# A change to a kernel

A Trainium2 kernel in raw Bass. Each change is traced through the code before it is run; then its result is given, and at the end why.

## The inputs

From the reference program:

~~~python
kernel_name = 'mk_macaron_d1_jaxref_r4_fb0402'
_drawn_inputs = setup_inputs
def setup_inputs(seed: int=0):
    np.random.seed(seed)
    _w = jnp.asarray
    def _L0_attn_setup():
        import jax, jax.numpy as jnp
        import numpy as np
        DIM_EMB = 256
        NUM_HEADS = 16
        DIM_HEAD = DIM_EMB // NUM_HEADS
        key = jax.random.key(seed)
        k1, k2, k3 = jax.random.split(key, 3)
        x = jax.random.normal(k1, (4, 512, DIM_EMB), dtype=jnp.float32)
        w_qkv = jax.random.normal(k2, (3 * NUM_HEADS * DIM_HEAD, DIM_EMB), dtype=jnp.float32) * DIM_EMB ** (-0.5)
        w_out = jax.random.normal(k3, (DIM_EMB, NUM_HEADS * DIM_HEAD), dtype=jnp.float32) * (NUM_HEADS * DIM_HEAD) ** (-0.5)
        return {'x': x, 'w_qkv': w_qkv, 'w_out': w_out}
    _L0_attn_in = _L0_attn_setup()
    def _L0_ffn_setup():
        import jax, jax.numpy as jnp
        import numpy as np
        BLOCK = 16
        _GRID = jnp.array([0.0, 0.5, 1.0, 1.5, 2.0, 3.0, 4.0, 6.0], dtype=jnp.float32)
        _MID = jnp.array([0.25, 0.75, 1.25, 1.75, 2.5, 3.5, 5.0], dtype=jnp.float32)
        def fp4_quant_dequant(x):
            shape = x.shape
            xb = x.reshape(shape[:-1] + (shape[-1] // BLOCK, BLOCK))
            scale = jnp.max(jnp.abs(xb), axis=-1, keepdims=True) / 6.0
            scale = jnp.maximum(scale, jnp.float32(1e-12))
            xn = xb / scale
            idx = jnp.searchsorted(_MID, jnp.abs(xn))
            q = _GRID[idx] * jnp.sign(xn) * scale
            return q.reshape(shape)
        def fp4_linear(x, w):
            xq = fp4_quant_dequant(x)
            wq = fp4_quant_dequant(w)
            return jnp.einsum('bsk,nk->bsn', xq, wq)
        key = jax.random.key(seed)
        k1, k2, k3, k4 = jax.random.split(key, 4)
        H, I = (256, 704)
        x = jax.random.normal(k1, (4, 1024, H), dtype=jnp.float32)
        w_gate = jax.random.normal(k2, (I, H), dtype=jnp.float32) * 0.02
        w_up = jax.random.normal(k3, (I, H), dtype=jnp.float32) * 0.02
        w_down = jax.random.normal(k4, (H, I), dtype=jnp.float32) * 0.02
        return {'x': x, 'w_gate': w_gate, 'w_up': w_up, 'w_down': w_down}
    _L0_ffn_in = _L0_ffn_setup()
    _d = {'L0_attn_x': _L0_attn_in['x'], 'L0_attn_w_qkv': _L0_attn_in['w_qkv'], 'L0_attn_w_out': _L0_attn_in['w_out'], 'L0_ffn_w_gate': _L0_ffn_in['w_gate'], 'L0_ffn_w_up': _L0_ffn_in['w_up'], 'L0_ffn_w_down': _L0_ffn_in['w_down']}
    _x0 = _d['L0_attn_x']
    _d['L0_attn_x'] = jax.random.normal(jax.random.fold_in(jax.random.key(seed), 1), (4, 2048, 256), dtype=_x0.dtype)
    del _x0
    return _d
def setup_inputs(seed=0):
    import zlib
    import numpy as np
    out = dict(_drawn_inputs(seed))
    spreads = {}
    factors = {}
    for name, (base, spread) in spreads.items():
        noise = np.random.default_rng([zlib.crc32(name.encode()), seed]).standard_normal(out[name].shape)
        drawn = base * np.exp(spread * noise) if base else spread * noise
        out[name] = jnp.asarray(drawn.astype(out[name].dtype))
    for name, factor in factors.items():
        out[name] = (out[name] * factor).astype(out[name].dtype)
    return out
~~~

## The kernel

This version passes the check below. Parts that the changes do not touch are left out, as marked.

~~~python
from contextlib import ExitStack
import numpy as np
import concourse.bass as bass
from concourse import mybir
ALU = mybir.AluOpType
ACT = mybir.ActivationFunctionType
AX = mybir.AxisListType
F32 = mybir.dt.float32
BF16 = mybir.dt.bfloat16
I32 = mybir.dt.int32
P = 128
D = 256
I = 704
H = 16
DH = 16
B, S = 4, 2048
KT = S // P
NT = B * KT
KD = D // P
BLK = 16
HW = I // 2
EVEN = I // P
PAIR = 2 * I // P
HALF_ROWS = I - EVEN * P
EPS = 1e-5
CHUNK = 4
FIRST = KT // 2
EXPONENT = 0x7F800000
ROUNDER = 1.5 * 2.0**22
UNIT = 2.0**22
SHRINK = 1.0 + 2.0**-22
TINY = 1e-12
def blocks_of(ap):
    return ap.rearrange("p (b k) -> p b k", k=BLK)
def spread(scale, width):
    return scale.unsqueeze(2).broadcast_to([P, width // BLK, BLK])
def staged(eng, step, n, back, ahead, unroll=2):
    lo = -(-(back + 2) // unroll) * unroll
    hi = lo + (n - ahead - lo) // unroll * unroll
# ... lines 40 to 55 left out
def load_head(sp, m, Q, K, n, loaded, lo=0, hi=LOADS):
# ... lines 57 to 73 left out
def store_head(sp, m, g):
    n, h = g // GROUP, g % GROUP
    rows = m.group(n)
    for c in range(4):
        sp.dma_start(rows[h * DH:(h + 1) * DH, c * 512:(c + 1) * 512], m.OT[32 * c:32 * c + DH, :]).then_inc(m.out_moved, 16)
        sp.dma_start(m.denom[h * DH + 4 * c:h * DH + 4 * (c + 1), :],
                     m.OT[32 * c + DH:32 * c + DH + 1, :].rearrange("o (j q) -> o j q", q=P)).then_inc(m.out_moved, 16)
def spread_denominators(sp, m, n):
# ... lines 82 to 86 left out
    for h in range(GROUP):
        sp.dma_start(m.factor[h * DH:(h + 1) * DH, :], m.denom_home[h:h + 1, :].broadcast_to([DH, S])).then_inc(m.factor_loaded, 16)
def invert_denominators(nc, dve, m, n):
    dve.wait_ge(m.out_moved, (n + 1) * GROUP * OUT_MOVES * 16)
    nc.vector.reciprocal(m.denom[:], m.denom[:]).then_inc(m.denom_inverted, 1)
def scale_group(nc, pool, m, n):
    rows = m.group(n)
    pool.wait_ge(m.factor_loaded, (n + 1) * GROUP * 16)
    for c in range(4):
        part = rows[:, c * 512:(c + 1) * 512]
# ... lines 97 to 126 stand in the diff
            for r in range(0, 6, 4):
                n = min(4, 6 - r)
                jobs.append(([qkv_raw[:, r + j, k * P:(k + 1) * P] for j in range(n)],
                             m.w_qkvT[:, k, r * P:(r + n) * P], P))
            jobs.append(([out_raw[:, j, k * P:(k + 1) * P] for j in range(KD)], m.w_outT[:, k, :], P))
        first_quantised = len(jobs)
        for k in range(KD):
            for r in range(0, GU, 4):
# ... lines 135 to 145 stand in the diff
                def load_x(n):
                    lo, hi, loaded = m.x_pieces[n]
                    b = lo // KT
                    sp.dma_start(m.x[:, lo:hi, :], x[b].rearrange("(p k) d -> p k d", k=KT)[:, lo - b * KT:hi - b * KT, :]).then_inc(loaded, 16)
                sp.dma_start(gu3[:, 0:full, :], w_gate[0:full * P, :].rearrange("(r p) d -> p r d", p=P)).then_inc(gate_loaded, 16)
                load_x(0)
                sp.dma_start(gu3[0:half, full, :], w_gate[full * P:I, :]).then_inc(up_loaded, 16)
                sp.dma_start(gu3[half:P, full, :], w_up[0:half, :]).then_inc(up_loaded, 16)
# ... lines 154 to 164 stand in the diff
                nc.gpsimd.memset(m.ident_bf[:], 0.0).then_inc(ident_zero, 1)
                pool.wait_ge(ident_zero, 2)
                for t in (m.ident, m.ident_bf):
                    nc.gpsimd.affine_select(out=t[:], in_=t[:], compare_op=ALU.not_equal, fill=1.0, base=0,
                                            pattern=[[-1, P]], channel_multiplier=1).then_inc(ident_ready, 1)
            @block.tensor
            def _(pe):
                pe.wait_ge(ident_ready, 2)
                pe.wait_ge(proj_loaded, 32)
# ... lines 174 to 181 stand in the diff
                        last = nc.tensor.transpose(ps[0:rows, j % 8, k * P:(k + 1) * P], piece, m.ident[:])
                    last.then_inc(turned, 1)
            @block.scalar
            def _(act):
                for j, (pieces, to, rows) in enumerate(jobs):
# ... lines 187 to 189 left out
                    nc.scalar.copy(to, ps[0:rows, j % 8, 0:len(pieces) * P]).then_inc(kept, 1)
                norm.roots(act, 1, FIRST, KT)
            @block.vector
            def _(dve):
                n = [0]
                def link(ins):
                    n[0] += 1
# ... lines 197 to 206 stand in the diff
                    link(nc.vector.reciprocal(inv[:, at], inv[:, at]))
                    link(nc.vector.tensor_tensor(blocks_of(s), blocks_of(r), spread(inv[:, at], hi - lo), ALU.mult))
                    link(nc.vector.tensor_scalar(M.bitcast(I32), s.bitcast(I32), EXPONENT, None, ALU.bitwise_and))
                    link(nc.vector.tensor_scalar(M, M, 1.0, ROUNDER, ALU.max, ALU.mult))
                    link(nc.vector.tensor_tensor(s, s, M, ALU.add))
                    link(nc.vector.tensor_tensor(s, s, M, ALU.subtract))
                    nc.vector.tensor_tensor(blocks_of(r), blocks_of(s), spread(scale[:, at], hi - lo), ALU.mult).then_inc(quantised, 1)
                dve.wait_ge(gate_loaded, 16)
                largest(0, W0)
# ... lines 216 to 220 left out
                dve.wait_ge(norm.stats_in, 1)
                norm.variance(dve, 0, 0, FIRST)
                dve.wait_ge(up_loaded, 48)
# ... lines 224 to 232 stand in the diff
                    last = nc.vector.bn_stats(m.stats[:, t, :], m.x[:, t, :])
                last.then_inc(norm.stats_in, 1)
# ... lines 235 to 266 stand in the diff
        self.nc, self.m = nc, m
        self.mean, self.diff, self.var, self.root, self.corr = (home[:, k * NT:(k + 1) * NT] for k in range(5))
        self.step, self.rooted, self.done, self.stats_in = (
            ctx.enter_context(nc.semaphore(f"{n}_{tag}")) for n in ("norm_step", "rooted", "normed", "stats_in"))
    def link(self, dve, ins, n, k):
        ins.then_inc(self.step, 1)
        dve.wait_ge(self.step, n * self.ALL_STEPS + k)
    def variance(self, dve, n, lo, hi):
        nc, at = self.nc, slice(lo, hi)
# ... lines 276 to 282 left out
        self.link(dve, nc.vector.scalar_tensor_tensor(out=var, in0=diff, scalar=D / 4.0, in1=var, op0=ALU.mult, op1=ALU.add), n, 6)
        nc.vector.tensor_scalar(var, var, 1.0 / D, EPS, ALU.mult, ALU.add).then_inc(self.step, 1)
    def roots(self, act, n, lo, hi):
        act.wait_ge(self.step, n * self.ALL_STEPS + self.VAR_STEPS)
        self.nc.scalar.activation(self.root[:, lo:hi], self.var[:, lo:hi], ACT.Sqrt).then_inc(self.rooted, 1)
    def finish(self, dve, n, lo, hi):
# ... lines 289 to 296 left out
        nc.vector.tensor_tensor(self.m.shift[:, at], self.mean[:, at], rstd, ALU.mult).then_inc(self.done, 1)
class LateNorm:
    PER_STEP, START = 2, 2
    def __init__(self, nc, m, norm, second, counted, x_ready, first_rooted):
        self.nc, self.m, self.norm, self.x_ready = nc, m, norm, x_ready
        self.second, self.counted, self.first_rooted = second, counted, first_rooted
        middle = second + KT
        self.groups = {1: (second - (KT if second > KT else KT - FIRST), second, -1)}
        for n, lo, hi in ((2, second, middle), (3, middle, NT)):
            self.groups[n] = (lo, hi, self.START + (hi - 1 - second) // self.PER_STEP)
    def wait_norm(self, act, tile):
        act.wait_ge(self.norm.done, 1 + sum(tile >= lo for lo, _, _ in self.groups.values()))
    def vector(self, dve, i):
        t = self.second + (i - self.START) * self.PER_STEP
        if self.second <= t < NT:
            for k in range(t, t + self.PER_STEP):
                self.x_ready(dve, k)
                last = self.nc.vector.bn_stats(self.m.stats[:, k, :], self.m.x[:, k, :])
            last.then_inc(self.norm.stats_in, 1)
        for n, (lo, hi, last) in self.groups.items():
            if i == last and (n > 1 or not self.first_rooted):
                dve.wait_ge(self.norm.stats_in, self.counted + (hi - self.second) // self.PER_STEP)
                self.norm.variance(dve, n, lo, hi)
            if i == last + 2:
                self.norm.finish(dve, n, lo, hi)
    def scalar(self, act, i):
        if i == -1 and not self.first_rooted:
            self.norm.roots(act, 1, *self.groups[1][0:2])
        for n in (2, 3):
            lo, hi, last = self.groups[n]
            if i == last + 1:
                self.norm.roots(act, n, lo, hi)
class NormAhead:
    LO, HI = 0, 3 * KT
    def __init__(self, nc, m, norm):
        self.nc, self.m, self.norm = nc, m, norm
    def vector(self, dve, i):
        if i == NT:
            dve.wait_ge(self.norm.stats_in, self.HI)
            self.norm.variance(dve, 0, self.LO, self.HI)
        if i == NT + 1:
            self.norm.finish(dve, 0, self.LO, self.HI)
    def scalar(self, act, i):
        if i == NT + 0:
            self.norm.roots(act, 0, self.LO, self.HI)
        if i == NT + 3:
            act.wait_ge(self.norm.done, 1)
            normalise_chunk(self.nc, act, self.m, 0)
# ... lines 345 to 347 left out
        last = nc.scalar.activation(m.y[:, j, :], m.x[:, t, :], ACT.Identity, bias=m.shift[:, t:t + 1], scale=m.rstd[:, t:t + 1])
    last.then_inc(m.y_ready, 1)
def ffn_phase(nc, m, tag, out, lead=None, tail=None):
    with ExitStack() as ctx:
        def sb(name, shape, dt=F32):
            return ctx.enter_context(nc.sbuf_tensor(f"{name}_{tag}", shape, dt))
        def sem(name):
            return ctx.enter_context(nc.semaphore(f"{name}_{tag}"))
        def bank(name, shape):
            return ctx.enter_context(nc.psum_tensor(f"{name}_{tag}", shape, F32))
# ... lines 358 to 365 left out
        zT = sb("zT", [P, 2, KD * P])
# ... lines 367 to 377 left out
        ps_hT, ps_zT = ps_T[:, 0:(PAIR - EVEN) * P], ps_T[:, (PAIR - EVEN) * P:]
        ps_dn = bank("ps_dn", [P, 2, 512])
        z_ready, z_step, z_scaled = sem("z_ready"), sem("z_step"), sem("z_scaled_ready")
        z_abs, h_abs, z_round, pool_z = (sem(n) for n in ("z_abs_ready", "h_abs_ready", "z_round_step", "pool_z_step"))
        zT_turned, zT_kept = sem("zT_turned"), sem("zT_kept")
        gu_done, silu_done, h_step, hq_ready = (sem(n) for n in ("gu_done", "silu_done", "h_step", "hq_ready"))
        hT_turned, hT_kept, main_done, dn_done, x_done = (sem(n) for n in ("hT_turned", "hT_kept", "dn_main_done", "dn_done", "x_done"))
        stats_done = tail.norm.stats_in if tail is not None else sem("stats_done")
        stored = sem("stored")
        AHEAD, TURN, DOWN, UPDATE = 4, 2, 3, 4
# ... lines 388 to 395 left out
        def chunks(t):
            return range(0, EVEN) if t % 2 == 0 else range(EVEN, PAIR)
        def at(step, i):
            step(i, i % 2, lambda k: 0 <= i + k < NT)
        if lead is not None:
            lead.take_banks([ps_gu[:, c] for c in range(4)] + [ps_dn[:, c] for c in range(2)])
        with nc.Block() as block:
# ... lines 403 to 408 stand in the diff
                        if live(2):
                            act.wait_ge(z_scaled, i + 3)
                        nc.scalar.activation(z[:, q, :], m.x[:, i + 4, :], ACT.Identity,
                                             bias=m.shift[:, bass.ds(i + 4, 1)], scale=m.rstd[:, bass.ds(i + 4, 1)]).then_inc(z_ready, 1)
                    if live(2):
                        act.wait_ge(z_scaled, i + 3)
# ... lines 415 to 425 stand in the diff
                    for a in range(2 if live(0) else 0):
                        act.wait_ge(gu_done, 2 * i + a + 1)
                        if live(-1):
                            act.wait_ge(h_step, (i - 1) * H_STEPS + a + 1)
                        nc.scalar.activation(half(silu, a), gate[:, a], ACT.Silu, scale=-1.0 / SHRINK).then_inc(silu_done, 1)
                    if live(-TURN):
                        act.wait_ge(hT_turned, i - TURN + 1)
                        t = i - TURN
                        if live(-TURN - 2):
                            act.wait_ge(dn_done if t % 2 else main_done, t - 1 if t % 2 else t // 2)
                        c = chunks(t)
                        nc.scalar.copy(hT[:, c[0] * P:(c[-1] + 1) * P], ps_hT[:, 0:len(c) * P]).then_inc(hT_kept, 1)
                if lead is None:
                    for i in range(-AHEAD, 0):
                        at(step, i)
                else:
                    lead.scalar(act, lambda i: at(step, i))
                    lead.late.scalar(act, -1)
# ... lines 444 to 451 stand in the diff
            def _(dve):
                def step(i, q, live):
                    here, z3, old = live(0), live(3), live(-UPDATE)
                    def link(k):
                        dve.wait_ge(h_step, i * H_STEPS + k)
                    if z3:
                        dve.wait_ge(z_ready, i + 4)
                        nc.vector.tensor_reduce(zamax[:], blocks_of(z[:, 1 - q, :]), AX.X, ALU.max, apply_absolute_value=True).then_inc(z_step, 1)
                    if z3:
                        dve.wait_ge(z_step, (i + 3) * Z_STEPS + 1)
                        if live(1):
                            dve.wait_ge(pool_z, (i + 2) * PZ_STEPS)
                        nc.vector.tensor_scalar(zscale[:, 1 - q, :], zamax[:], SHRINK / 6.0, TINY, ALU.mult, ALU.max).then_inc(z_step, 1)
                    if z3:
                        dve.wait_ge(z_step, (i + 3) * Z_STEPS + 2)
                        nc.vector.reciprocal(zinv[:, 1 - q, :], zscale[:, 1 - q, :]).then_inc(z_step, 1)
                    if live(2):
# ... lines 469 to 471 left out
                        nc.vector.scalar_tensor_tensor(out=zr[:], in0=zA[:], scalar=ROUNDER, in1=zs[:, q, :],
                                                       op0=ALU.max, op1=ALU.add).then_inc(z_round, 1)
                    if live(-1):
                        dve.wait_ge(h_abs, i)
                        nc.vector.scalar_tensor_tensor(out=hs[:, 1 - q, :], in0=hA[:, 1 - q, :], scalar=ROUNDER, in1=hs[:, 1 - q, :],
                                                       op0=ALU.max, op1=ALU.add).then_inc(h_step, 1)
                    if live(2):
                        dve.wait_ge(z_round, (i + 2) * R_STEPS + 1)
                        nc.vector.scalar_tensor_tensor(out=zr[:], in0=zA[:], scalar=ROUNDER, in1=zr[:],
                                                       op0=ALU.max, op1=ALU.subtract).then_inc(z_round, 1)
                    if live(-1):
# ... lines 483 to 485 left out
                        nc.vector.scalar_tensor_tensor(out=hr[:], in0=hA[:, 1 - q, :], scalar=ROUNDER, in1=hs[:, 1 - q, :],
                                                       op0=ALU.max, op1=ALU.subtract).then_inc(h_step, 1)
                    for a in range(2 if here else 0):
                        dve.wait_ge(silu_done, 2 * i + a + 1)
                        nc.vector.tensor_tensor(half(h, a), up[:, a], half(silu, a), ALU.mult).then_inc(h_step, 1)
                    if old:
                        t = i - UPDATE
                        dve.wait_ge(dn_done, t + 1)
                        nc.vector.scalar_tensor_tensor(out=m.x[:, t, :], in0=ps_dn[:, t % 2, 0:D], scalar=0.5 / SHRINK**2,
                                                       in1=m.x[:, t, :], op0=ALU.mult, op1=ALU.add).then_inc(x_done, 1)
                    if here:
                        link(2)
                        nc.vector.tensor_reduce(hamax[:], blocks_of(h[:]), AX.X, ALU.max, apply_absolute_value=True).then_inc(h_step, 1)
# ... lines 499 to 501 left out
                    if here:
# ... lines 503 to 505 left out
                        nc.vector.tensor_scalar(hscale[:, q, :], hamax[:], SHRINK / 6.0, TINY, ALU.mult, ALU.max).then_inc(h_step, 1)
                    if here:
                        link(4)
                        nc.vector.reciprocal(hinv[:], hscale[:, q, :]).then_inc(h_step, 1)
                    if here:
                        link(5)
                        nc.vector.tensor_tensor(blocks_of(hs[:, q, :]), blocks_of(h[:]), spread(hinv[:], I), ALU.mult).then_inc(h_step, 1)
                if lead is None:
                    for i in range(-AHEAD, 0):
                        at(step, i)
                else:
                    lead.vector(dve, lambda i: at(step, i))
                    if lead.late is not None:
# ... lines 519 to 526 stand in the diff
            def _(pool):
                def step(i, q, live):
                    if live(4):
                        pool.wait_ge(z_step, (i + 5) * Z_STEPS)
                        nc.gpsimd.tensor_tensor(blocks_of(zs[:, q, :]), blocks_of(z[:, q, :]), spread(zinv[:, q, :], D), ALU.mult).then_inc(z_scaled, 1)
                    if live(3):
                        pool.wait_ge(z_round, (i + 4) * R_STEPS)
                        if live(1):
                            pool.wait_ge(zT_turned, i + 2)
                        nc.gpsimd.tensor_tensor(blocks_of(zq[:, 1 - q, :]), blocks_of(zr[:]), spread(zscale[:, 1 - q, :], D), ALU.mult).then_inc(pool_z, 1)
                    if live(0):
                        pool.wait_ge(h_step, (i + 1) * H_STEPS)
                        if live(-2):
                            pool.wait_ge(hT_turned, i - q)
                        nc.gpsimd.tensor_tensor(blocks_of(hq[:, q * I:(q + 1) * I]), blocks_of(hr[:]), spread(hscale[:, q, :], I), ALU.mult).then_inc(hq_ready, 1)
# ... lines 542 to 549 left out
            def _(pe):
                def turn_h(t):
# ... lines 552 to 554 left out
                    pe.wait_ge(zT_kept, min(t + TURN + 2, NT))
# ... lines 556 to 558 left out
                def down(t):
# ... lines 560 to 563 left out
                    for u in range(2 * odd):
                        rows = slice(u * HALF_ROWS, (u + 1) * HALF_ROWS)
# ... lines 566 to 574 left out
                def turn_z(i, q, live):
                    pe.wait_ge(pool_z, (i + 2) * PZ_STEPS)
                    if live(0):
                        pe.wait_ge(zT_kept, i + 1)
                    if live(-TURN - 1):
                        pe.wait_ge(hT_kept, i - TURN)
                    for k in range(KD):
                        last = nc.tensor.transpose(ps_zT[:, k * P:(k + 1) * P], zq[:, 1 - q, k * P:(k + 1) * P], m.ident[:])
                    last.then_inc(zT_turned, 1)
                def step(i, q, live):
                    first = isinstance(i, int) and i == 0
                    if live(1) and not first:
                        turn_z(i, q, live)
                    if live(0):
                        pe.wait_ge(zT_kept, i + 1)
                        if first and lead is not None:
                            lead.wait_weights(pe)
                        for a in range(2):
                            if live(-1):
                                pe.wait_ge(h_step, (i - 1) * H_STEPS + a + 1)
                            for k in range(KD):
                                for c in (a, 2 + a):
                                    last = nc.tensor.matmul(ps_gu[:, c, 0:HW], zT[:, q, k * P:(k + 1) * P],
                                                            m.w_guT[:, k, c * HW:(c + 1) * HW], start=(k == 0), stop=(k == KD - 1))
# ... lines 599 to 607 stand in the diff
                else:
                    lead.tensor(pe, lambda i: at(step, i))
                for i in range(NT):
                    at(step, i)
# ... lines 612 to 640 left out
def split_minus_max(nc, pool, m, n):
    def link(ins, k):
        ins.then_inc(m.neg_step, 1)
        pool.wait_ge(m.neg_step, n * NEG_STEPS + k)
# ... lines 645 to 648 left out
    nc.gpsimd.tensor_tensor(m.neg_parts[:, 2], m.neg_rest, m.neg_parts[:, 1], ALU.subtract).then_inc(m.neg_step, 1)
# ... lines 650 to 653 left out
def store_parts(sp, m, s, i, parts):
    W, per_batch = CHUNK * P, KT // CHUNK
    b, cc = i // per_batch, i % per_batch
    for part in range(PARTS):
        rows = m.qk_parts[s, part].rearrange("(b f p) t -> b p f t", b=B, p=P)
        sp.dma_start(rows[b, :, :, cc * W:(cc + 1) * W], parts[part][:, 2 * s:2 * s + 2, :]).then_inc(m.parts_stored[i % 2], 16)
def project_phase(nc, m, norm):
    C = CHUNK
    NC = NT // C
    W = C * P
# ... lines 664 to 669 left out
    with ExitStack() as ctx:
        def sb(name, shape, dt=F32):
            return ctx.enter_context(nc.sbuf_tensor(name, shape, dt))
        def sem(name):
            return ctx.enter_context(nc.semaphore(name))
# ... lines 675 to 680 left out
        ps_T = ctx.enter_context(nc.psum_tensor("ps_yT", [P, KD, W], F32))
# ... lines 682 to 696 left out
        with nc.Block() as block:
# ... lines 698 to 837 left out
            def _(sp):
# ... lines 839 to 841 left out
                for i in range(NC):
# ... lines 843 to 847 left out
                    if i in loads:
                        n, lo, hi = loads[i]
# ... lines 850 to 857 left out
def attend_phase(nc, m):
    NH = B * H
    SLOTS = 3
# ... lines 861 to 869 left out
    with ExitStack() as ctx:
        def sb(name, shape, dt=F32):
            return ctx.enter_context(nc.sbuf_tensor(name, shape, dt))
        def sem(name):
            return ctx.enter_context(nc.semaphore(name))
# ... lines 875 to 898 left out
        class Ring:
            def __init__(self, start, phase):
                self.n, self.bank = start, phase % RING
# ... lines 902 to 909 left out
        with nc.Block() as block:
            @block.sync
            def _(sp):
# ... lines 913 to 932 left out
                chunks = NT // CHUNK
# ... lines 934 to 961 left out
            def _(act):
# ... lines 963 to 967 left out
                def body(g, s):
                    for kt in range(KT):
                        for half in range(2):
# ... lines 971 to 973 left out
                            nc.scalar.activation(probs[:, (2 * kt + half) % 4, :], ps_s[:, half, :], ACT.Exp,
                                                 scale=float(DH) ** -0.5).then_inc(exped, 1)
# ... lines 976 to 1011 left out
            def _(pe):
# ... lines 1013 to 1063 left out
                def tail():
                    values(NH - 1, (NH - 1) % SLOTS, KT - 1)
                heads(pe, body, tail)
class Merge:
# ... lines 1068 to 1074 left out
    def __init__(self, nc, m, norm, ctx):
        self.nc, self.m, self.norm = nc, m, norm
        self.y_done, self.x_done, self.w_loaded = (ctx.enter_context(nc.semaphore(n)) for n in ("y_done", "x2_done", "ffn_w_back"))
        self.late = LateNorm(nc, m, norm, 2 * KT, 2 * self.PER_BATCH, self.x_ready, False)
# ... lines 1079 to 1081 left out
    def take_banks(self, banks):
        self.banks = banks
    def bank(self, i):
        return self.banks[(i + 4) % len(self.banks)].rearrange("p (t d) -> p t d", t=self.G)
    def wait_norm(self, act, tile):
        self.late.wait_norm(act, tile)
# ... lines 1088 to 1093 stand in the diff
        sp.dma_start(m.w_ffn[:], m.w_ffn_home).then_inc(self.w_loaded, 16)
        spread_denominators(sp, m, self.LASTG)
    def gpsimd(self, pool, step):
        scale_group(self.nc, pool, self.m, self.LASTG)
        for i in range(-4, 0):
            step(i)
    def tensor(self, pe, step):
        nc, m = self.nc, self.m
        for i in range(self.NG):
# ... lines 1103 to 1105 left out
            if i >= len(self.banks):
                pe.wait_ge(self.x_done, i - len(self.banks) + 1)
# ... lines 1108 to 1115 left out
    def scalar(self, act, step):
        self.norm.roots(act, 0, 0, KT)
        for i in range(-4, 0):
            step(i)
    def vector(self, dve, step):
        nc, m, G = self.nc, self.m, self.G
        invert_denominators(nc, dve, m, self.LASTG)
        for i in range(self.NG):
            dve.wait_ge(self.y_done, i + 1)
            tiles = m.x[:, i * G:(i + 1) * G, :]
            nc.vector.tensor_tensor(tiles, self.bank(i), tiles, ALU.add).then_inc(self.x_done, 1)
            if i < 2 * self.PER_BATCH:
                dve.wait_ge(self.x_done, i + 1)
                for t in range(G):
                    last = nc.vector.bn_stats(m.stats[:, i * G + t, :], m.x[:, i * G + t, :])
                last.then_inc(self.norm.stats_in, 1)
            if i == self.NORM_AFTER:
                dve.wait_ge(self.norm.stats_in, i + 1)
                self.norm.variance(dve, 0, 0, KT)
                self.norm.finish(dve, 0, 0, KT)
            if i in self.STEP_AFTER:
                step(self.STEP_AFTER[i])
def program(nc, x, w_qkv, w_out, w_gate, w_up, w_down, out, qk_parts, w_ffn_home, denom_home):
    with ExitStack() as ctx:
        def sb(name, shape, dt=F32):
            return ctx.enter_context(nc.sbuf_tensor(name, shape, dt))
        m = Memory()
        m.x = sb("x_res", [P, NT, D])
        m.va = sb("v_then_heads", [P, NT * D])[:]
        m.w_ffn = sb("w_ffn", [P, KD * 2 * I + PAIR * D])
        m.w_guT = m.w_ffn[:, 0:KD * 2 * I].rearrange("p (k i) -> p k i", k=KD)
        m.w_dnT = m.w_ffn[:, KD * 2 * I:].rearrange("p (c d) -> p c d", d=D)
# ... lines 1148 to 1151 left out
        m.ident = sb("ident", [P, P])
# ... lines 1153 to 1156 left out
        m.qk_loaded = [ctx.enter_context(nc.semaphore(f"qk_loaded{s}")) for s in range(3)]
        m.qk_loaded0 = m.qk_loaded[0]
        m.low_part = ctx.enter_context(nc.semaphore("low_part"))
        m.parts_stored = [ctx.enter_context(nc.semaphore(f"parts_stored{q}")) for q in range(2)]
        m.neg_ready, m.neg_step, m.neg_loaded = (ctx.enter_context(nc.semaphore(n)) for n in ("neg_ready", "neg_step", "neg_loaded"))
        m.third_head = m.w_ffn[:, S:2 * S]
        small = m.w_ffn[:, 2 * S:]
        m.spare_parts = small[:, 2 * P:2 * P + 2 * CHUNK * P]
        m.neg, m.neg_rest, m.zeros = (small[:, k * KT:(k + 1) * KT] for k in range(3))
        m.neg_padded = small[:, 3 * KT:3 * KT + P // 2].bitcast(BF16)
        m.neg_parts = m.neg_padded[:, 0:3 * KT].rearrange("p (a t) -> p a t", t=KT)
        m.neg_turned = small[:, 3 * KT + P:3 * KT + P + P // 4].bitcast(BF16)
# ... lines 1169 to 1175 stand in the diff
        m.y = sb("y", [P, CHUNK, D])
        m.OT = m.y[:].rearrange("p c d -> p (c d)")[:, 0:512]
# ... lines 1178 to 1184 stand in the diff
            m.mx = m.stats[:].rearrange("p t s -> p (t s)")[:, 0:3 * 4 * KT].rearrange("p (s t k) -> p s t k", s=3, k=4)
            project_phase(nc, m, norm)
            y_and_norm.close()
            m.o_kept, m.out_moved, m.denom_inverted, m.denom_stored, m.factor_loaded, m.out_scaled = (
                ctx.enter_context(nc.semaphore(n))
                for n in ("o_kept", "out_moved", "denom_inverted", "denom_stored", "factor_loaded", "out_scaled"))
            attend_phase(nc, m)
        ffn_phase(nc, m, "f2", out, lead=Merge(nc, m, Norm(nc, m, ctx, "n3", m.y[:].rearrange("p c d -> p (c d)")[:, 5 * P:]), ctx))
INS = ["L0_attn_x", "L0_attn_w_qkv", "L0_attn_w_out", "L0_ffn_w_gate", "L0_ffn_w_up", "L0_ffn_w_down"]
def kernel(**inputs):
# ... lines 1195 to 1198 left out
    for name in INS:
        a = np.ascontiguousarray(inputs[name])
        arrays[f"in_{name}"] = a
        args.append(nc.dram_tensor(f"in_{name}", a.shape, mybir.dt.from_np(a.dtype), kind="ExternalInput").ap())
    out = nc.dram_tensor("out", (B, S, D), F32, kind="ExternalOutput").ap()
    qk_parts = nc.dram_tensor("qk_parts_dram", (2, 3, B * H * DH, S), BF16, kind="Internal").ap()
# ... lines 1205 to 1209 left out
~~~

## The check

Each version is built for the chip and then run in the instruction-level simulator with its race detector on. The run must end, and the outputs must be finite and agree with the reference within bounds. A version can fail by a data race, a semaphore race, a deadlock, NaN or inf, wrong values, a read of memory that it has not written, or a refusal by the build. The simulator fills memory that was never written with NaN and refuses most reads of bytes that still belong to an earlier tile.

## Change 1, to the kernel above

~~~diff
--- before.py
+++ after.py
@@ -97,30 +97,28 @@
         nc.gpsimd.tensor_tensor(part, part, m.factor[:, c * 512:(c + 1) * 512], ALU.mult).then_inc(m.out_scaled, 1)
 def weights_phase(nc, m, x, w_qkv, w_out, w_gate, w_up, w_down, norm):
     GU = 2 * I // P
-    W1, W2 = GU * D, KD * I
+    W1 = GU * D
     with ExitStack() as ctx:
         def sb(name, shape, dt=F32):
             return ctx.enter_context(nc.sbuf_tensor(name, shape, dt))
         def sem(name):
             return ctx.enter_context(nc.semaphore(name))
-        raw = sb("w_raw", [P, W1 + W2])
-        gu, dn = raw[:, 0:W1], raw[:, W1:W1 + W2]
+        gu = sb("w_raw", [P, W1])[:]
         gu3 = gu.rearrange("p (r d) -> p r d", d=D)
-        dn3 = dn.rearrange("p (r i) -> p r i", i=I)
         qkv_raw = sb("qkv_raw", [P, 6, D])
         out_raw = sb("out_raw", [P, KD, D])
-        scaled = m.va[:, 0:W1 + W2]
-        rounder = m.va[:, W1 + W2:2 * (W1 + W2)]
-        NB = (W1 + W2) // BLK
+        scaled = m.va[:, 0:W1]
+        rounder = m.va[:, W1:2 * W1]
+        NB = W1 // BLK
         W0 = I // P * D
         amax, scale, inv = (sb(n, [P, NB]) for n in ("w_amax", "w_scale", "w_inv"))
         ps = ctx.enter_context(nc.psum_tensor("w_ps", [P, 8, 512], F32))
-        gate_loaded, up_loaded, down_loaded, proj_loaded = (sem(n) for n in ("gate_w_loaded", "up_w_loaded", "down_w_loaded", "proj_w_loaded"))
+        gate_loaded, up_loaded, proj_loaded = (sem(n) for n in ("gate_w_loaded", "up_w_loaded", "proj_w_loaded"))
         half = I - (I // P) * P
         full = I // P
         ident_zero, ident_ready = sem("ident_zero"), sem("ident_ready")
         dve_step = sem("w_dve_step")
-        gu_quantised, dn_quantised = sem("gate_up_quantised"), sem("down_quantised")
+        gu_quantised = sem("gate_up_quantised")
         turned, kept = sem("w_turned"), sem("w_kept")
         jobs = []
         for k in range(KD):
@@ -135,11 +133,6 @@
                 n = min(4, GU - r)
                 jobs.append(([gu3[:, r + j, k * P:(k + 1) * P] for j in range(n)],
                              m.w_guT[:, k, r * P:(r + n) * P], P))
-        first_down = len(jobs)
-        for c in range(PAIR):
-            rows = P if c != EVEN else HALF_ROWS
-            lo = c * P if c <= EVEN else c * P - I
-            jobs.append(([dn3[:, j, lo:lo + rows] for j in range(KD)], m.w_dnT[0:rows, c, :], rows))
         with nc.Block() as block:
             @block.sync
             def _(sp):
@@ -154,11 +147,9 @@
                 sp.dma_start(gu3[:, full + 1:GU, :], w_up[half:I, :].rearrange("(r p) d -> p r d", p=P)).then_inc(up_loaded, 16)
                 sp.dma_start(qkv_raw[:], w_qkv.rearrange("(r p) d -> p r d", p=P)).then_inc(proj_loaded, 16)
                 sp.dma_start(out_raw[:], w_out.rearrange("(r p) d -> p r d", p=P)).then_inc(proj_loaded, 16)
-                sp.dma_start(dn3, w_down.rearrange("(r p) i -> p r i", p=P)).then_inc(down_loaded, 16)
+                sp.dma_start(m.dn_raw.rearrange("p (r i) -> p r i", i=I), w_down.rearrange("(r p) i -> p r i", p=P)).then_inc(m.dn_loaded, 16)
                 for n in range(1, len(m.x_pieces)):
                     load_x(n)
-                sp.wait_ge(kept, first_down + 1)
-                sp.dma_start(m.w_dnT[HALF_ROWS:P, EVEN, :], m.w_dnT[0:P - HALF_ROWS, 0, :]).then_inc(m.half_copied, 16)
             @block.gpsimd
             def _(pool):
                 nc.gpsimd.memset(m.ident[:], 0.0).then_inc(ident_zero, 1)
@@ -174,8 +165,6 @@
                 for j, (pieces, _, rows) in enumerate(jobs):
                     if j == first_quantised:
                         pe.wait_ge(gu_quantised, 1)
-                    if j == first_down:
-                        pe.wait_ge(dn_quantised, 1)
                     if j >= 8:
                         pe.wait_ge(kept, j - 7)
                     for k, piece in enumerate(pieces):
@@ -197,10 +186,10 @@
                     ins.then_inc(dve_step, 1)
                     dve.wait_ge(dve_step, n[0])
                 def largest(lo, hi):
-                    link(nc.vector.tensor_reduce(amax[:, lo // BLK:hi // BLK], blocks_of(raw[:, lo:hi]), AX.X, ALU.max, apply_absolute_value=True))
+                    link(nc.vector.tensor_reduce(amax[:, lo // BLK:hi // BLK], blocks_of(gu[:, lo:hi]), AX.X, ALU.max, apply_absolute_value=True))
                 def quantise(lo, hi, quantised):
                     at = slice(lo // BLK, hi // BLK)
-                    r, s, M = raw[:, lo:hi], scaled[:, lo:hi], rounder[:, lo:hi]
+                    r, s, M = gu[:, lo:hi], scaled[:, lo:hi], rounder[:, lo:hi]
                     nc.vector.tensor_scalar(scale[:, at], amax[:, at], 1.0 / 6.0, TINY, ALU.mult, ALU.max).then_inc(dve_step, 1)
                     n[0] += 1
                     link(nc.vector.tensor_scalar(inv[:, at], amax[:, at], SHRINK / 6.0, TINY, ALU.mult, ALU.max))
@@ -224,9 +213,6 @@
                 largest(W0, W1)
                 quantise(0, W1, gu_quantised)
                 norm.finish(dve, 0, 0, FIRST)
-                dve.wait_ge(down_loaded, 16)
-                largest(W1, W1 + W2)
-                quantise(W1, W1 + W2, dn_quantised)
                 _, _, x_loaded = m.x_pieces[1]
                 dve.wait_ge(x_loaded, 16)
                 for t in range(FIRST, KT):
@@ -235,32 +221,106 @@
                 dve.wait_ge(norm.stats_in, 2)
                 norm.variance(dve, 1, FIRST, KT)
 class FirstLead:
-    def __init__(self, nc, m, norm):
-        self.m = m
+    DN_JOBS = {1: (0, 4), 2: (4, 8), 3: (8, PAIR)}
+    SLOTS = 4
+    def __init__(self, nc, m, norm, ctx):
+        self.nc, self.m = nc, m
         self.starts = {lo: loaded for lo, _, loaded in m.x_pieces[2:]}
         self.late = LateNorm(nc, m, norm, KT, 2, self.x_ready, True)
+        self.dn_step, self.dn_quantised, self.dn_turned, self.dn_kept, self.half_copied = (
+            ctx.enter_context(nc.semaphore(n)) for n in ("dn_w_step", "dn_quantised", "dn_w_turned", "dn_w_kept", "w_half_copied"))
+        W = KD * I
+        self.raw, self.scaled, self.rounder = m.dn_raw, m.va[:, 0:W], m.va[:, W:2 * W]
+        self.amax, self.scale, self.inv = (m.va[:, 2 * W + k * (W // BLK):2 * W + (k + 1) * (W // BLK)] for k in range(3))
     def x_ready(self, dve, tile):
         if tile in self.starts:
             dve.wait_ge(self.starts[tile], 16)
     def take_banks(self, banks):
-        pass
+        self.banks = banks[4:6]
+    def slot(self, job):
+        k = job % self.SLOTS
+        return self.banks[k // 2][:, k % 2 * D:(k % 2 + 1) * D]
+    def rows(self, c):
+        return HALF_ROWS if c == EVEN else P
     def wait_norm(self, act, tile):
         self.late.wait_norm(act, tile)
     def wait_weights(self, pe):
-        pe.wait_ge(self.m.half_copied, 16)
+        pass
+    def wait_down(self, pe, tile):
+        if tile == 0:
+            pe.wait_ge(self.dn_kept, self.DN_JOBS[3][0] + 1)
+        if tile == 1:
+            pe.wait_ge(self.dn_kept, PAIR)
+            pe.wait_ge(self.half_copied, 16)
     def sync(self, sp):
-        sp.wait_ge(self.m.half_copied, 16)
+        m = self.m
+        sp.wait_ge(self.dn_kept, EVEN + 1)
+        sp.dma_start(m.w_dnT[HALF_ROWS:P, EVEN, :], m.w_dnT[0:P - HALF_ROWS, 0, :]).then_inc(self.half_copied, 16)
+        sp.wait_ge(self.dn_kept, PAIR)
+        sp.wait_ge(self.half_copied, 16)
     def gpsimd(self, pool, step):
         for i in range(-4, 0):
             step(i)
     def scalar(self, act, step):
         for i in range(-4, 0):
             step(i)
-    def vector(self, dve, step):
-        for i in range(-4, 0):
-            step(i)
+    def scalar_end(self, act, i):
+        lo, hi = self.DN_JOBS.get(i, (0, 0))
+        for c in range(lo, hi):
+            rows = self.rows(c)
+            act.wait_ge(self.dn_turned, c + 1)
+            self.nc.scalar.copy(self.m.w_dnT[0:rows, c, :], self.slot(c)[0:rows, :]).then_inc(self.dn_kept, 1)
     def tensor(self, pe, step):
         step(-1)
+    def tensor_mid(self, pe, i):
+        dn3 = self.raw.rearrange("p (r i) -> p r i", i=I)
+        lo, hi = self.DN_JOBS.get(i, (0, 0))
+        for c in range(lo, hi):
+            if c == 0:
+                pe.wait_ge(self.dn_quantised, 1)
+            if c >= self.SLOTS:
+                pe.wait_ge(self.dn_kept, c - self.SLOTS + 1)
+            rows = self.rows(c)
+            first = c * P if c <= EVEN else c * P - I
+            for r in range(KD):
+                last = self.nc.tensor.transpose(self.slot(c)[0:rows, r * P:(r + 1) * P], dn3[:, r, first:first + rows], self.m.ident[:])
+            last.then_inc(self.dn_turned, 1)
+    def link(self, dve, ins, k):
+        ins.then_inc(self.dn_step, 1)
+        dve.wait_ge(self.dn_step, k)
+    def dn_scales(self, dve):
+        nc = self.nc
+        dve.wait_ge(self.m.dn_loaded, 16)
+        self.link(dve, nc.vector.tensor_reduce(self.amax, blocks_of(self.raw), AX.X, ALU.max, apply_absolute_value=True), 1)
+        self.link(dve, nc.vector.tensor_scalar(self.scale, self.amax, 1.0 / 6.0, TINY, ALU.mult, ALU.max), 2)
+        self.link(dve, nc.vector.tensor_scalar(self.inv, self.amax, SHRINK / 6.0, TINY, ALU.mult, ALU.max), 3)
+        self.link(dve, nc.vector.reciprocal(self.inv, self.inv), 4)
+    def dn_scaled(self, dve):
+        nc, W = self.nc, KD * I
+        self.link(dve, nc.vector.tensor_tensor(blocks_of(self.scaled), blocks_of(self.raw), spread(self.inv, W), ALU.mult), 5)
+    def dn_constants(self, dve):
+        nc = self.nc
+        self.link(dve, nc.vector.tensor_scalar(self.rounder.bitcast(I32), self.scaled.bitcast(I32), EXPONENT, None, ALU.bitwise_and), 6)
+        self.link(dve, nc.vector.tensor_scalar(self.rounder, self.rounder, 1.0, ROUNDER, ALU.max, ALU.mult), 7)
+    def dn_rounded(self, dve):
+        nc = self.nc
+        self.link(dve, nc.vector.tensor_tensor(self.scaled, self.scaled, self.rounder, ALU.add), 8)
+        self.link(dve, nc.vector.tensor_tensor(self.scaled, self.scaled, self.rounder, ALU.subtract), 9)
+    def dn_final(self, dve):
+        nc, W = self.nc, KD * I
+        nc.vector.tensor_tensor(blocks_of(self.raw), blocks_of(self.scaled), spread(self.scale, W), ALU.mult).then_inc(self.dn_quantised, 1)
+    def vector(self, dve, step):
+        self.dn_scales(dve)
+        step(-4)
+        step(-3)
+        self.dn_scaled(dve)
+        step(-2)
+        self.dn_constants(dve)
+        step(-1)
+        self.dn_rounded(dve)
+    def vector_end(self, dve, i):
+        if i == 0:
+            self.dn_final(dve)
 class Norm:
     VAR_STEPS, ALL_STEPS = 7, 12
     def __init__(self, nc, m, ctx, tag, home):
@@ -403,6 +463,11 @@
             @block.scalar
             def _(act):
                 def step(i, q, live):
+                    if live(1):
+                        act.wait_ge(zT_turned, i + 2)
+                        if live(-1):
+                            act.wait_ge(gu_done, 2 * i)
+                        nc.scalar.copy(zT[:, 1 - q, :], ps_zT).then_inc(zT_kept, 1)
                     if live(4):
                         if lead is not None:
                             lead.wait_norm(act, i + 4)
@@ -415,11 +480,6 @@
                         if live(1):
                             act.wait_ge(z_round, (i + 2) * R_STEPS)
                         nc.scalar.activation(zA[:], zs[:, q, :], ACT.Abs, scale=UNIT).then_inc(z_abs, 1)
-                    if live(1):
-                        act.wait_ge(zT_turned, i + 2)
-                        if live(-1):
-                            act.wait_ge(gu_done, 2 * i)
-                        nc.scalar.copy(zT[:, 1 - q, :], ps_zT).then_inc(zT_kept, 1)
                     if live(-1):
                         act.wait_ge(h_step, (i - 1) * H_STEPS + 6)
                         nc.scalar.activation(hA[:, 1 - q, :], hs[:, 1 - q, :], ACT.Abs, scale=UNIT).then_inc(h_abs, 1)
@@ -444,8 +504,8 @@
                 nc.scalar.activation(warm[:], m.ident[:, 0:1], ACT.Silu)
                 for i in range(NT + UPDATE):
                     at(step, i)
-                    if lead is not None and lead.late is not None:
-                        lead.late.scalar(act, i)
+                    lead.scalar_end(act, i)
+                    lead.late.scalar(act, i)
                     if tail is not None:
                         tail.scalar(act, i)
             @block.vector
@@ -519,8 +579,8 @@
                         lead.late.vector(dve, -1)
                 for i in range(NT + UPDATE):
                     at(step, i)
-                    if lead is not None and lead.late is not None:
-                        lead.late.vector(dve, i)
+                    lead.vector_end(dve, i)
+                    lead.late.vector(dve, i)
                     if tail is not None:
                         tail.vector(dve, i)
             @block.gpsimd
@@ -599,9 +659,12 @@
                             last.then_inc(gu_done, 1)
                             if first and a == 0:
                                 turn_z(i, q, live)
+                    if live(0):
+                        lead.tensor_mid(pe, i)
                     if live(-TURN):
                         turn_h(i - TURN)
                     if live(-DOWN):
+                        lead.wait_down(pe, i - DOWN)
                         down(i - DOWN)
                 if lead is None:
                     at(step, -1)
@@ -1088,6 +1151,14 @@
     def wait_weights(self, pe):
         pe.wait_ge(self.w_loaded, 16)
         pe.wait_ge(self.x_done, self.NG)
+    def wait_down(self, pe, tile):
+        pass
+    def tensor_mid(self, pe, i):
+        pass
+    def scalar_end(self, act, i):
+        pass
+    def vector_end(self, dve, i):
+        pass
     def sync(self, sp):
         m = self.m
         store_head(sp, m, B * H - 1)
@@ -1169,7 +1240,8 @@
         m.neg_T = small[0:3 * KT, 3 * KT + P // 2:3 * KT + P].bitcast(BF16)
         pieces = (0, FIRST) + tuple(KT * b for b in range(1, B + 1))
         m.x_pieces = [(lo, hi, ctx.enter_context(nc.semaphore(f"x_loaded{lo}"))) for lo, hi in zip(pieces, pieces[1:])]
-        m.half_copied = ctx.enter_context(nc.semaphore("w_half_copied"))
+        m.dn_loaded = ctx.enter_context(nc.semaphore("down_w_loaded"))
+        m.dn_raw = m.va[:, 3 * S:3 * S + KD * I]
         first_norm = Norm(nc, m, ctx, "n1", m.va[:, 5 * S:])
         weights_phase(nc, m, x, w_qkv, w_out, w_gate, w_up, w_down, first_norm)
         y_and_norm = ctx.enter_context(ExitStack())
@@ -1178,7 +1250,7 @@
         m.denom = m.y[:].rearrange("p c d -> p (c d)")[:, 512:512 + P]
         m.y_ready = y_and_norm.enter_context(nc.semaphore("y_ready"))
         norm = Norm(nc, m, y_and_norm, "n2", m.va[:, 6 * S:])
-        ffn_phase(nc, m, "f1", None, lead=FirstLead(nc, m, first_norm), tail=NormAhead(nc, m, norm))
+        ffn_phase(nc, m, "f1", None, lead=FirstLead(nc, m, first_norm, ctx), tail=NormAhead(nc, m, norm))
         m.first_group, m.factor = (sb(n, [P, S]) for n in ("first_group", "factor"))
         with ExitStack() as heads_only:
             m.Q0, m.K0 = (heads_only.enter_context(nc.sbuf_tensor(n, [ROWS, S], BF16)) for n in ("Q0", "K0"))
~~~

### Trace

1. The diff, in order.
- `weights_phase`: the w_down columns leave `raw`, `scaled`, `rounder` and the down jobs; `down_loaded`, `dn_quantised` and `half_copied` leave the block.
- Sync: w_down now goes to `m.dn_raw` with `m.dn_loaded`; the half copy is removed.
- PE and DVE: the down wait, `largest` and `quantise` are removed.
- `FirstLead`: gains four PSUM slots in two `ps_dn` banks, down quantisation in `m.va`, `dn_step`, `dn_quantised`, `dn_turned`, `dn_kept`, `half_copied`, and hooks.
- ffn ACT: the `zT` copy moves to the head of `step`; `scalar_end` is called.
- ffn DVE: `vector_end`. ffn PE: `tensor_mid` and `wait_down`.
- `Merge`: four empty hooks.
- `program`: `m.dn_loaded`, `m.dn_raw`, and a `ctx` argument.

2. `m.va` ranges. W1 = 11*256 = 2816, so the weights block uses columns 0:2816 and 2816:5632. `m.dn_raw` is 6144:7552. The n1 home starts at 10240 and takes 5*64 = 320 columns; the n2 home starts at 12288. In f1, W = 1408: `scaled` 0:1408, `rounder` 1408:2816, and three tables of 88 columns to 3080. No printed range overlaps another that is live. The weights block's users of 0:5632 are its own DVE instructions, earlier on the engine that reuses them, and `link`, the block's own or the one in `norm.finish`, covers their completion. Closed.

3. Who writes `dn_raw` before its first read? The DMA increments `m.dn_loaded` by 16, and `dn_scales` has `dve.wait_ge(self.m.dn_loaded, 16)`. `link` counts 1 to 9, each waited for, so the same-engine reads that the Trainium skill (VectorE page) calls unsafe without a semaphore are ordered. `dn_final` increments `dn_quantised`, and PE waits for 1 at c == 0. Closed.

4. Shapes. Job c = 5: rows 64, `first` = 640, so columns 640:704. Job 6: first = 768 - 704 = 64, rows 128, ending at 192; job 10 ends at 704. Each transpose writes [rows, 128] fp32 to PSUM, two per slot, 256 columns. The ACT copy reads [rows, 256] into `w_dnT[0:rows, c]`. These match the removed jobs. The half copy moves chunk 0 rows 0:64 to chunk 5 rows 64:128, after `dn_kept` reaches 6. Closed.

5. Can the moved `zT` copy deadlock? ACT step i first waits for `zT_turned` i+2. PE's `turn_z` at step i waits for `pool_z` of tile i+1. Pool does that tile at step i-2 and needs `z_round` from DVE step i-1, whose `z_abs` comes from ACT step i-1. It also waits for `zT_kept` i+1 (ACT step i-1) and `hT_kept` i-2 (ACT step i-1). At i = 0 PE turns z after the a = 0 matmuls, which need `zT_kept` 1 from ACT step -1. In `Merge`, `wait_weights` needs `x_done` for all groups, whose DVE steps need only ACT steps up to -1. No cycle shows in the printed waits.

6. Can the down jobs deadlock?
- i = 1: PE issues jobs 0 to 3 after gate-up 1. `dn_quantised` follows DVE step 0, which needs `silu_done` 2. ACT reaches `scalar_end(1)` after `gu_done` 4, which PE posted before `tensor_mid(1)`.
- i = 2: job 4 waits for `dn_kept` 1, job 7 for 4, all from `scalar_end(1)`.
- i = 3: jobs 8, 9 and 10 wait for 5, 6 and 7, from `scalar_end(2)`. ACT step 3 waits for `hT_turned` 2, which PE posts by `turn_h(1)` before `wait_down(0)` asks for 9. No cycle.

7. Weight readiness. `down(0)` at i = 3 waits for `dn_kept` 9, so chunks 0 to 8 are stored; an even tile's chunks are 0 to 4. `down(1)` waits for 11 and for `half_copied` 16. The `sync` hook waits for both. Byte order on `w_dnT` is sound.

8. PSUM by bank. `take_banks` receives four `ps_gu` banks, then two `ps_dn` banks; `banks[4:6]` are the two `ps_dn` banks. `slot(job)` has k = job % 4, bank k // 2, columns k % 2 * 256 onward. Slots 0 and 1 are the halves of one 2 KiB bank, slots 2 and 3 the halves of the other. Are PE and ACT kept apart per bank, as the Trainium skill (PSUM page) requires by bank and quadrant, disjoint columns included?

9. First trip. PE transposes job 0 into slot 0 and increments `dn_turned` to 1. ACT may then run `nc.scalar.copy(..., self.slot(0))`. Job 1 has c = 1 < SLOTS, so PE waits for nothing and writes slot 1 of the same bank. Nothing orders ACT's read for job 0 with PE's write for job 1. ACT may be late here because of its Silu work, so overlap in time is not certain, but no wait prevents it. The pair 2 and 3 has the same shape.

10. Middle trip. Job 4 writes slot 0 after `dn_kept` 1. Job 1's read of slot 1, the same bank, ends only at `dn_kept` 2. Could an earlier PE wait at step 2 cover it? `zT_kept` 3 comes from the head of ACT step 1, before `scalar_end(1)`; `h_step` comes from DVE behind `silu_done` of tile 1, also before it; beyond `zT_kept`, `turn_z` asks only for `pool_z` 4, behind the `z_abs` of ACT step 1, before it too. None covers job 1's read. Job 8 behind `dn_kept` 5 repeats the pattern against job 5.

11. Last trip. `wait_down(pe, 0)` waits for `self.DN_JOBS[3][0] + 1` = 9. That frees slot 0 of bank 0. ACT's next instruction, the copy of job 9, reads slot 1, columns 256:512 of bank 0. PE goes to `down(0)`, whose output is `ps_dn[:, 0, 0:D]`, as DVE's read `ps_dn[:, t % 2, 0:D]` shows. The body of `down` is partly left out, but a wait on `hT_kept` for tile 0 would be met at ACT step 2, and one for tile 1 at ACT step 3, both before `scalar_end(3)`. Job 9 is already turned by then, so ACT starts its copy just as PE is released. Both touch partitions in the same quadrants, so real overlap is likely.

12. Could disjoint columns excuse this? The kernel's own `ps_T` has `ps_hT` in columns 0:768 and `ps_zT` in 768:1024, sharing the second bank with no common byte. `turn_z` still waits for `hT_kept`, and `turn_h` for `zT_kept`. Those waits keep PE off a bank that ACT reads. The weights block gives each job a whole bank, `j % 8`. The new slots have only byte-level protection, so the suspicion stands.

13. Remaining places. DVE's read for tile 0 follows `dn_done` 1, which comes in `down(1)` and follows `dn_kept` 11, so no ACT copy remains. SBUF shrinks by 1408 columns in the weights block. The transposes overwrite, and no accumulation group is open in `ps_dn` at steps 1 to 3. The empty `Merge` hooks supply every new call.

14. Weighing. Quantisation, weight bytes and waits hold. The fault is the half-bank slots: ACT reads and PE writes of one `ps_dn` bank are unordered from jobs 0 and 1 on, and most likely overlap at `down(0)` against the copy of job 9. The forecast is a PSUM bank conflict; the remaining doubt is whether the detector reports pairs with disjoint columns.

Verdict before the run: it fails with a data race (chance of passing: 24 in 100).

### Result

The version failed with a data race.

~~~text
PsumBankConflict: PSUM bank conflict (core 0): Activation READ(ps_dn_f1) and the earlier PE WRITE(ps_dn_f1) both use PSUM bank 6, partitions 0-31, and nothing orders them: the earlier instruction is PE instruction #64 and engine Activation is only synchronized with PE instructions through #62.
Prior Instruction I-4438 :  PE Matmult out=[dt.float32@ps_dn_f1_set+384:[[1024, 128], [1, 128]]] in=[dt.float32@ident_set:[[128, 128], [1, 128]], dt.float32@v_then_heads_set+6976:[[16384, 128], [1, 128]]] start_tensor_calc=True stop_tensor_calc=True is_transpose=True tile_size=(128, 128) tile_position=(0, 0)  update:S[dn_w_turned]++1
Current Instruction I-301 : ACT TensorCopy wait:S[dn_w_turned]>=1 out=[dt.float32@w_ffn_set+2816:[[5632, 128], [1, 256]]] in=[dt.float32@ps_dn_f1_set:[[1024, 128], [1, 256]]]  update:S[dn_w_kept]++1
~~~

## Trying a fix

Step 9 found it: PE #64 is job 1's transpose into slot 1 (`+384`), and I-301, waiting for `dn_turned` 1, reads slot 0 of bank 6 knowing PE only through #62. Steps 10 and 11 give the same slip; waits must count whole bank pairs.

~~~diff
--- before.py
+++ after.py
@@ -249,5 +249,5 @@
     def wait_down(self, pe, tile):
         if tile == 0:
-            pe.wait_ge(self.dn_kept, self.DN_JOBS[3][0] + 1)
+            pe.wait_ge(self.dn_kept, self.DN_JOBS[3][0] + 2)
         if tile == 1:
             pe.wait_ge(self.dn_kept, PAIR)
@@ -269,5 +269,5 @@
         for c in range(lo, hi):
             rows = self.rows(c)
-            act.wait_ge(self.dn_turned, c + 1)
+            act.wait_ge(self.dn_turned, min(c // 2 * 2 + 2, PAIR))
             self.nc.scalar.copy(self.m.w_dnT[0:rows, c, :], self.slot(c)[0:rows, :]).then_inc(self.dn_kept, 1)
     def tensor(self, pe, step):
@@ -280,5 +280,5 @@
                 pe.wait_ge(self.dn_quantised, 1)
             if c >= self.SLOTS:
-                pe.wait_ge(self.dn_kept, c - self.SLOTS + 1)
+                pe.wait_ge(self.dn_kept, c // 2 * 2 - self.SLOTS + 2)
             rows = self.rows(c)
             first = c * P if c <= EVEN else c * P - I
~~~

ACT now reads a bank after both its jobs are turned; PE rewrites it at `dn_kept` 2, 4, 6 or 8, and `down(0)` waits for 10. The new risk is deadlock, but group bounds 4 and 8 are even, the job waits are met by the previous step's copies, and `turn_h(1)` precedes the wait for 10. A fault in left-out lines that this one hid remains possible. Chance of passing: 85 in 100.

The patched version passed the check.

The run confirms that the three waits together satisfy the check and do not deadlock in the simulator; the patched version was not run on a chip. It does not show which waits were needed singly: neither the reuse wait nor the `down(0)` wait was tested alone. The patch cures the fault, giving up overlap of copying one half of a bank with turning the other. The rest of the change stays.

## Why change 1 failed

The Trainium skill's PSUM page decides the case: two engines need order per bank and quadrant, disjoint columns included. A wait that covers one half of a bank therefore does not protect the bank. Before the change these lines were protected by `j % 8`, a whole bank per job, and `pe.wait_ge(kept, j - 7)`.

A chip is exposed too: that page reports `PSUM_COLLISION`, status 1004 and wrong reads when such accesses overlap. Whether jobs 0 and 1 overlap in time is not run.

The trace in hindsight. The forecast was right, by the true cause. Steps 8 and 9 decided it, with the very pair of the message. Step 13 is false: "SBUF shrinks by 1408 columns in the weights block"; the three tables also lose 88 columns each, so it is 1408 + 264 = 1672. Its words "no accumulation group is open in `ps_dn` at steps 1 to 3" hold only while the transposes are issued: at i = 3 `step` calls `down(0)`, which writes `ps_dn`, after `tensor_mid`. The result settles step 14's doubt: the checker reports disjoint columns. The further conflicts of steps 10 and 11, job 4 against job 1 and `down(0)` against job 9, were not run alone; the printed waits leave them open, and the patched version orders both. Step 11's `hT_kept` waits, and step 13's claim that `dn_done` 1 comes in `down(1)`, rest on left-out lines of `down`.

To carry over. When a change packs several slots into one PSUM bank, check that any two accesses by different engines among PE, ACT and DVE to the same bank and 32-partition quadrant are ordered, whichever columns they touch. Here that means the producer's increment, the reuse wait and the wait of the bank's later user.
